# A change to a kernel

A Trainium2 kernel in raw Bass. Each change is traced through the code before it is run; then its result is given, and at the end why.

## The inputs

From the reference program:

~~~python
kernel_name = 'mk_seq_preln_d2_jaxref_r8_a792a7'
~~~

The reference program's inputs, by name, type and shape:

~~~text
L0_attn_x: float32 [16, 256, 128]
L0_attn_time_decay: float32 [128]
L0_attn_time_first: float32 [128]
L0_attn_time_shift: float32 [1, 1, 128]
L0_attn_Wk: float32 [128, 128]
L0_attn_Wv: float32 [128, 128]
L0_attn_Wr: float32 [128, 128]
L0_attn_Wck: float32 [512, 128]
L0_attn_Wcv: float32 [128, 512]
L0_attn_Wcr: float32 [128, 128]
L0_attn_ln1_w: float32 [128]
L0_attn_ln1_b: float32 [128]
L0_attn_ln2_w: float32 [128]
L0_attn_ln2_b: float32 [128]
L0_ffn_w1_w: float32 [512, 128]
L0_ffn_w1_s: float32 [512]
L0_ffn_w2_w: float32 [512, 128]
L0_ffn_w2_s: float32 [512]
L0_ffn_h1_w: float32 [512, 512]
L0_ffn_h1_s: float32 [512]
L0_ffn_h2_w: float32 [512, 512]
L0_ffn_h2_s: float32 [512]
L0_ffn_w3_w: float32 [128, 512]
L0_ffn_w3_s: float32 [128]
L1_attn_Wq: float32 [128, 1024]
L1_attn_Wk: float32 [128, 1024]
L1_attn_Wv: float32 [128, 1024]
L1_attn_Wo: float32 [1024, 128]
L1_attn_bo: float32 [128]
L1_ffn_Wqkv: float32 [6, 128, 3072]
L1_ffn_q_scale: float32 [6, 64]
L1_ffn_k_scale: float32 [6, 64]
L1_ffn_Wo: float32 [6, 1024, 128]
L1_ffn_ln_g: float32 [6, 128]
L1_ffn_ln_b: float32 [6, 128]
L1_ffn_W1: float32 [6, 128, 682]
L1_ffn_b1: float32 [6, 682]
L1_ffn_W2: float32 [6, 341, 128]
L1_ffn_b2: float32 [6, 128]
~~~

## The kernel

This version passes the check below. Parts that the changes do not touch are left out, as marked.

~~~python
import concourse.bass as bass
from concourse import mybir
from contextlib import ExitStack
F32 = mybir.dt.float32
F32R = mybir.dt.float32r
BF16 = mybir.dt.bfloat16
ACT = mybir.ActivationFunctionType
ALU = mybir.AluOpType
AXX = mybir.AxisListType.X
P = 128
C = 128
SEQS, T = 16, 256
NT = SEQS * T // P
TPS = T // P
H, DH = 16, 64
PAIRS = H // 2
INNER = H * DH
HID = 512
HB = HID // P
LAYERS = 6
WIN = 32
# ... lines 22 to 24 left out
FBLK = [min(P, FF - c * P) for c in range(-(-FF // P))]
EPS = 1e-5
MASKED = -1.0e30
EXP_SET = "natural_log_exp_and_others"
class Chain:
    def __init__(self, eng, sem, per_step, step):
        self.eng, self.sem, self.base, self.per_step, self.n = eng, sem, step * per_step, per_step, 0
    def __call__(self, ins):
        self.n += 1
        ins.then_inc(self.sem, 1)
        self.eng.wait_ge(self.sem, self.base + self.n)
    def put(self, ins):
        self.n += 1
        ins.then_inc(self.sem, 1)
        return self.base + self.n
    def wait(self, count):
        self.eng.wait_ge(self.sem, count)
    def end(self):
        assert self.n == self.per_step, (self.n, self.per_step)
LOADS_A, LOADS_B, LOADS_C, LOADS_CONST, CONSTS = 3, 4, 5, 10, 7
PHASES = 4
def build(nc, dram, out):
    ctx = ExitStack()
    with ctx:
# ... lines 49 to 54 left out
        x_all = sb("x_all", [P, NT, C])
# ... lines 56 to 67 left out
        m_vo = sb("m_vo", [P, H, C])
        wvt = sb("wvt", [P, PAIRS, C])
        wo = sb("wo", [P, PAIRS, C])
        wqk_stage = sb("wqk_stage", [P, 2 * INNER])
# ... lines 72 to 88 left out
        class Local:
            def __init__(self, at=0, source=None):
                self.at = at
                self.source = arena if source is None else source
            def __call__(self, *shape):
                n = 1
                for s in shape:
                    n *= s
                v = self.source[:, self.at:self.at + n]
                self.at += n
                assert self.at <= ARENA, self.at
                names = " ".join("abcd"[i] for i in range(len(shape)))
                if len(shape) > 1:
                    v = v.rearrange(f"p ({names}) -> p {names}", **{"abcd"[i]: s for i, s in enumerate(shape)})
                return v
# ... lines 104 to 110 left out
        weights.at = weights_c.at
# ... lines 112 to 128 left out
        stored = sem("stored")
# ... lines 130 to 136 left out
        LANES, UT = 2, 4
# ... lines 138 to 140 left out
        la.at = weights.at
# ... lines 142 to 179 left out
        def phase_a_vector_steps(dve, step):
# ... lines 181 to 184 left out
            def stats(src, i):
                for t in range(UT):
                    ins = nc.vector.bn_stats(a_st[i][:, t, :], src(t))
                link(ins)
                nc.vector.memset(a_w[i], 0.0)
                for t in range(UT):
                    ins = nc.vector.bn_aggr(a_mv[i][:, t, :], a_st[i][:, t, :])
                link(ins)
            def normalise(dst, src, i):
                rsqrt_step(link, a_var[i], a_y[i], a_w[i])
                for t in range(UT):
                    last = nc.vector.tensor_scalar(dst[:, t, :], src(t), a_mv[i][:, t, 0:1], a_y[i][:, t:t + 1],
                                                   ALU.subtract, ALU.mult)
                return last
            for i in range(LANES):
                stats(lambda t: tiles(i, t), i)
                nc.vector.tensor_scalar(a_var[i], a_mv[i][:, :, 1], EPS, None, ALU.add).then_inc(a_var1, 1)
            for i in range(LANES):
# ... lines 203 to 205 left out
                nc.vector.tensor_scalar(a_var[i], a_mv[i][:, :, 1], EPS, None, ALU.add).then_inc(a_var2, 1)
            for i in range(LANES):
                dve.wait_ge(a_y2, n + i)
                normalise(a_hn[i], lambda t: a_x1[i][:, t, :], i).then_inc(a_hn_ready, 1)
# ... lines 210 to 214 left out
            for i in range(LANES):
# ... lines 216 to 219 left out
                nc.vector.tensor_tensor(a_g[i], a_m[i][:, :, :T], a_m[i][:, :, 1:], ALU.subtract).then_inc(a_ge_in, 1)
                nc.vector.tensor_tensor(a_ek[i], a_k[i], a_m[i][:, :, 1:], ALU.subtract).then_inc(a_ge_in, 1)
            for i in range(LANES):
                dve.wait_ge(a_ge, n + i)
                for s in range(2):
                    nc.vector.tensor_tensor_scan(a_bs[i][:, s, 1:], a_g[i][:, s, :], a_ek[i][:, s, :], 1.0,
                                                 ALU.mult, ALU.add).then_inc(a_bs_ready, 1)
            for i in range(LANES):
# ... lines 228 to 232 left out
                nc.vector.tensor_scalar(a_e1[i], a_d[i], TF, 0.0, ALU.subtract, ALU.min).then_inc(a_e_in, 1)
                nc.vector.tensor_scalar(a_e2[i], a_d[i], TF, 0.0, ALU.subtract, ALU.max).then_inc(a_e_in, 1)
            for i in range(LANES):
# ... lines 236 to 245 left out
                nc.vector.tensor_tensor(a_x1t[i], a_d[i], a_x1t[i], ALU.add).then_inc(a_xr, 1)
            for i in range(LANES):
                dve.wait_ge(a_tr2, n + i)
                stats(lambda t: bT1[i][:, t * C:(t + 1) * C], i)
                nc.vector.tensor_scalar(a_var[i], a_mv[i][:, :, 1], EPS, None, ALU.add).then_inc(a_var3, 1)
            for i in range(LANES):
                dve.wait_ge(a_y3, n + i)
                normalise(a_hn[i], lambda t: bT1[i][:, t * C:(t + 1) * C], i).then_inc(a_h2n, 1)
# ... lines 254 to 258 left out
            for i in range(LANES):
# ... lines 260 to 263 left out
                nc.vector.tensor_tensor(a_x1t[i], a_x1t[i], a_d[i], ALU.add).then_inc(a_out, 1)
# ... lines 265 to 272 left out
        def phase_a_scalar_steps(act, step):
# ... lines 274 to 300 left out
            for i in range(LANES):
                act.wait_ge(a_bs_ready, 2 * (n + i))
                nc.scalar.activation(a_d[i], a_bs[i][:, :, :T], ACT.Ln).then_inc(a_bb, 1)
# ... lines 304 to 327 left out
        def phase_a_gpsimd_steps(pool, step):
            n = LANES * step + 1
            link = Chain(pool, a_pool_chain, 2 * LANES, step)
            for i in range(LANES):
# ... lines 332 to 335 left out
                nc.gpsimd.tensor_tensor(a_e2[i], a_e2[i], a_v[i], ALU.mult).then_inc(a_den, 1)
# ... lines 337 to 380 left out
        lb.at = weights.at
# ... lines 382 to 403 left out
        b_up, b_silu, b_hid, b_gelu, b_down, b_o_ready, b_ot, b_x_done = (
# ... lines 405 to 419 left out
        def weights_b_low(pool):
            pool.wait_ge(b_w_hi, len(weights_b))
            for hi, lo, full in weights_b:
                nc.gpsimd.tensor_tensor(lo, full, hi.bitcast(F32), ALU.subtract).then_inc(b_w_hi, 1)
# ... lines 424 to 429 left out
        def phase_b_vector(dve):
            link = Chain(dve, b_chain, 5, 0)
            for t in range(NT):
                ins = nc.vector.bn_stats(b_st[:, t, :], x_all[:, t, :])
            link(ins)
            for t in range(NT):
                ins = nc.vector.bn_aggr(b_mv[:, t, :], b_st[:, t, :])
            link(ins)
            nc.vector.tensor_scalar(b_var, b_mv[:, :, 1], EPS, None, ALU.add).then_inc(b_fixed, 1)
# ... lines 439 to 444 left out
            def part(hi, lo, full):
                link(nc.vector.tensor_copy(hi, full))
                nc.vector.tensor_tensor(lo, full, hi.bitcast(F32), ALU.subtract).then_inc(b_part, 1)
# ... lines 448 to 450 left out
            def gated(u, c):
# ... lines 452 to 455 left out
                link(nc.vector.scalar_tensor_tensor(b_sl_full, bank[2 + c % 2][:, :], scale_b(1, c), b_sl[:, c % 2, :],
                                                    ALU.mult, ALU.mult))
                part(b_h[:, 0, c, :], b_h[:, 1, c, :], b_sl_full)
# ... lines 459 to 464 stand in the diff
                for c in range(HB):
                    gated(u, c)
# ... lines 467 to 473 left out
                    split_tokens(u + 1)
                dve.wait_ge(b_ot, u + 1)
# ... lines 476 to 481 stand in the diff
            nc.scalar.activation(b_y, b_var, ACT.Ln).then_inc(b_fixed, 1)
            act.wait_ge(b_fixed, 2)
# ... lines 484 to 506 left out
        def phase_b_tensor(pe):
# ... lines 508 to 518 left out
            for u in range(SB_):
                parts = PARTS_B * u
                pe.wait_ge(b_part, parts + 1)
                for c in range(HB):
                    if c >= 2:
                        pe.wait_ge(b_part, parts + c)
                    for half in range(2):
                        at = half * HID + c * P
# ... lines 527 to 530 left out
                pe.wait_ge(b_x_done, u + 1)
# ... lines 532 to 549 left out
                for t in range(UT):
                    last = nc.tensor.transpose(bank[5][:, t * P:(t + 1) * P], b_o[:, t * P:(t + 1) * P], ident[:, :])
                last.then_inc(b_ot, 1)
        TURNS = PAIRS
# ... lines 554 to 560 stand in the diff
        c_wq, c_wk, c_wv = lc(INNER), lc(INNER), lc(INNER)
        c_qk = [lc(PAIRS, 2, T) for _ in range(2)]
        c_v = [lc(TPS, INNER) for _ in range(2)]
        c_e = lc(2, 2, TPS, T)
        c_pt = lc(2, 2, TPS, T)
        c_ot = [lc(PAIRS, T) for _ in range(2)]
        c_nm, c_sum, c_inv = lc(2, 2, TPS), lc(2, 2, TPS), lc(2, 2, TPS)
        (c_fixed, c_chain, c_rstd, c_turned, c_w_act, c_w_dve, c_xn_ready, c_xtp, c_xt_ready, c_qkp, c_qk_ready, c_vp, c_v_ready,
         c_unit, c_free, c_s, c_max, c_exp, c_recip, c_prob, c_tp, c_pt0, c_pt1, c_pv, c_o_ready, c_x_done) = (
            sem("c_" + s) for s in ("fixed chain rstd turned w_act w_dve xn xtp xt qkp qk vp v unit free s max exp recip prob "
# ... lines 571 to 575 left out
        OUT_TURN, XT_TURN = 1, 6
        def head_products(pe, left, right, ready, done, base, first_bank=5):
            for g in range(4):
                if g >= 2:
                    pe.wait_ge(done, base + g - 1)
# ... lines 581 to 586 left out
        def unit(n, left, t, second):
            index = 0
            for u in range(t + 1):
                if left > 0 and (u < t or second):
                    index += 1
                if u < t and has_second(n, left, u):
                    index += 1
            if isinstance(n, int) and n == 0:
                return index
            return n * UNITS - 1 - (1 if left == 0 else 0) + index
        def has_second(n, left, t):
            if t == OUT_TURN:
                return not (isinstance(n, int) and n == 0)
            return left > 0 and t in V_TURNS or left > 1 and t == XT_TURN
# ... lines 601 to 607 left out
        def sequences_c(eng, turns):
            for s in range(2):
                turns(s, s, 2)
            with eng.Fori(1, SEQS // 2 - 1) as two:
                for s in range(2):
                    turns(two * 2 + s, s, 2)
# ... lines 614 to 626 stand in the diff
            link.end()
            def normalise(m):
                tile = (m & (SEQS - 1)) * TPS
                for t in range(TPS):
                    last = nc.vector.tensor_scalar(
                        c_xn[:, t, :], x_all[:, bass.ds(tile + t, 1), :].rearrange("p a c -> p (a c)"),
                        c_mv[:, bass.ds(tile + t, 1), 0], c_y[:, bass.ds(tile + t, 1)], ALU.subtract, ALU.mult)
                last.then_inc(c_xn_ready, 1)
            def maximum(g, r):
                for hd in range(2):
                    dve.wait_ge(c_s, 2 * g + hd + 1)
                    last = nc.vector.tensor_reduce(out=c_nm[:, r, hd, :], in_=score_bank(r, hd)[:, :].rearrange("p (j k) -> p j k", j=TPS),
                                                   op=ALU.max, axis=AXX, negate=True)
                last.then_inc(c_max, 1)
            def probabilities(g, r):
# ... lines 642 to 644 left out
                for hd in range(2):
                    for j in range(TPS):
                        last = nc.vector.tensor_scalar(c_e[:, r, hd, j, :], c_e[:, r, hd, j, :], c_inv[:, r, hd, j:j + 1], None, ALU.mult)
                last.then_inc(c_prob, 1)
            def read_probabilities(g, r):
                dve.wait_ge(c_tp, 2 * g + 2)
                wait_past(dve, c_pv, g - 1)
                nc.vector.tensor_copy(c_pt[:, r, 1, :, :], prob_bank(1)[:, :].rearrange("p (k q) -> p k q", k=TPS)).then_inc(c_pt1, 1)
# ... lines 653 to 658 stand in the diff
                nc.vector.tensor_tensor(xs, xs, bank[7][:, 0:TPS * C].rearrange("p (j c) -> p j c", j=TPS), ALU.add).then_inc(c_free, 1)
            normalise(0)
            dve.wait_ge(loaded_c, LOADS_C * 16)
            for g in (1, 3, 5):
                _, into, scale = TURNED[g // 2]
                dve.wait_ge(c_turned, g + 1)
                nc.vector.tensor_scalar(into[:, g % 2 * 512:(g % 2 + 1) * 512], bank[g][:, :], scale, None, ALU.mult).then_inc(c_w_dve, 1)
            dve.wait_ge(c_xtp, 1)
            normalise(1)
# ... lines 668 to 673 left out
            def sequence_turns(n, s, left):
                for t in range(TURNS):
                    g = n * TURNS + t
                    read_probabilities(g, t % 2)
                    if left > 0 or t + 1 < TURNS:
                        probabilities(g + 1, (t + 1) % 2)
                    if left > 0 or t + 2 < TURNS:
                        maximum(g + 2, t % 2)
                    if t == OUT_TURN and has_second(n, left, t):
                        residual(n - 1, unit(n, left, t, True))
                    if t in V_TURNS and left > 0:
                        dve.wait_ge(c_unit, unit(n, left, t, True) + 1)
                        read_v(c_v[1 - s], V_TURNS[t], bank[7]).then_inc(c_free, 1)
                    if t == XT_TURN - 3 and left > 1:
                        if isinstance(n, int) and n == 0:
                            dve.wait_ge(c_xtp, 2)
# ... lines 690 to 698 stand in the diff
            act.wait_ge(c_fixed, 2)
            nc.scalar.activation(c_y, c_y, ACT.Exp, scale=-0.5).then_inc(c_rstd, 1)
            def exponentials(g, r):
                act.wait_ge(c_max, g + 1)
                wait_past(act, c_tp, 2 * g - 2)
                for hd in range(2):
                    for j in range(TPS):
# ... lines 706 to 708 left out
            def read_probabilities(g, r):
                act.wait_ge(c_tp, 2 * g + 1)
                wait_past(act, c_pv, g - 1)
                nc.scalar.activation(c_pt[:, r, 0, :, :], prob_bank(0)[:, :].rearrange("p (k q) -> p k q", k=TPS), ACT.Copy)\
# ... lines 713 to 730 left out
            def sequence_turns(n, s, left):
                for t in range(TURNS):
# ... lines 733 to 738 left out
                    if left > 0:
                        act.wait_ge(c_unit, unit(n, left, t, False) + 1)
                        read_qk(c_qk[1 - s], t, bank[7]).then_inc(c_free, 1)
                    if left > 0 or t + 2 < TURNS:
                        exponentials(g + 2, t % 2)
                    if t == XT_TURN and left > 1:
                        act.wait_ge(c_unit, unit(n, left, t, True) + 1)
                        nc.scalar.activation(c_xt[:, s, :], bank[7][:, 0:T], ACT.Copy).then_inc(c_free, 1)
            sequences_c(act, sequence_turns)
            read_outputs(LAST_C - 1, c_ot[1], TURNS - 1)
        def phase_c_tensor(pe):
# ... lines 750 to 825 left out
            def sequence_turns(n, s, left):
                for t in range(TURNS):
# ... lines 828 to 831 left out
                    elif left > 0:
                        pe.wait_ge(c_free, unit(n, left, t + 2 - TURNS, False) + 1)
                        scores(g + 2, t % 2, 1 - s, t + 2 - TURNS)
                    if left > 0:
                        wait_past(pe, c_free, unit(n, left, t, False))
                        queries_keys(bank[7], 1 - s, t).then_inc(c_unit, 1)
                    if t == 0:
                        if isinstance(n, int) and n == 0:
                            pe.wait_ge(c_v_ready, 4)
                        else:
                            pe.wait_ge(c_free, unit(n, left, 0, False))
                    attend(g, t % 2, s, t)
                    if has_second(n, left, t):
                        pe.wait_ge(c_free, unit(n, left, t, True))
# ... lines 846 to 852 left out
            pe.wait_ge(c_free, unit(SEQS - 1, 0, OUT_TURN, True) + 1)
            output(SEQS - 1, 1).then_inc(c_unit, 1)
        ld = Local()
        LAST = LAYERS * SEQS - 1
        TOTAL = LAST + 1
        QUADS = H // 4
        NF = len(FBLK)
        CHUNKS = 8
        KS = 3
        d_xt = [ld(T) for _ in range(3)]
        d_sq = [ld(2, T) for _ in range(4)]
        d_t = [ld(2, 2, T) for _ in range(KS)]
        d_rot = [ld(4, 2, T) for _ in range(2)]
        d_q = ld(2, 4, T)
        d_k = ld(2, 4, 2, WIN + T)
        d_y, d_w = ld(T), ld(T)
        d_rq = ld(NW, WIN)
        d_zh, d_z = z_split[:, 0, :], z_split[:, 1, :]
        d_e = [ld(2 * 2 * QUADS, 2 * WIN) for _ in range(2)]
        d_pt = [ld(2 * 2 * QUADS * 2, WIN) for _ in range(2)]
        d_mx, d_sum, d_inv = ([ld(2 * 2 * QUADS) for _ in range(2)] for _ in range(3))
# ... lines 874 to 884 stand in the diff
         s_xtp, s_xt, s_split, s_proj, s_sq, s_sa, s_xh, s_rp, s_ad, s_sm, s_y, s_r, s_zh, s_z, s_rq, s_R, s_mR, s_dk, s_dq,
         s_s, s_sub, s_rm, s_exp, s_inv, s_prob, s_pt, s_u, s_uev, s_at, s_x2, s_x2p, s_xf, s_mean, s_xsq, s_var,
         d_chain, d_act_chain, s_y2, s_xc, s_xn, s_up, s_gl, s_h, s_ffo, s_x_done, s_m, s_mvo, s_whi, s_wlo, s_tab,
         loaded_qk, loaded_sc, loaded_vo, loaded_w1, loaded_w2) = (
            sem("d_" + s) for s in (
                "sel basep base zk normed zero stats kept "
                "xtp xt split proj sq sa xh rp ad sm y r zh z rq R mR dk dq "
                "s sub rm exp inv prob pt u uev at x2 x2p xf mean xsq var "
                "chain act_chain y2 xc xn up gl h ffo x_done m mvo whi wlo tab "
# ... lines 894 to 900 stand in the diff
            if count >= 1:
                eng.wait_ge(s, count)
        def here(n):
            return 0 <= n <= LAST
        def layer_of(n):
            return n // SEQS
# ... lines 907 to 913 left out
        def tokens(n):
            return slice(n % SEQS * TPS, n % SEQS * TPS + TPS)
        QK_SCALE = 8.0
        def phase_d_constants(pool):
            nc.gpsimd.memset(sel[:, :, :], 0.0).then_inc(s_sel, 1)
            pool.wait_ge(s_sel, 1)
            for m in range(2):
                for r in range(4):
                    at = r * 8 + m * 4
                    nc.gpsimd.memset(sel[r * WIN:(r + 1) * WIN, m, at:at + 4], 1.0).then_inc(s_sel, 1)
            pool.wait_ge(s_sel, 9)
            pool.wait_ge(loaded_const, LOADS_CONST * 16)
            for k in range(4):
                a = 0 if k < 2 else DH // 2
                nc.gpsimd.tensor_copy(base_stage[:, k, :, :, :],
                                      rope[:, :, k, a:a + DH // 2].unsqueeze(2).to_broadcast([P, TPS, 4, DH // 2])).then_inc(s_sel, 1)
        SELS = 13
        def split_high(i):
            m, g = i // 4, i % 4
            at = (1 - m) * INNER + g * 4 * DH
            return (wqk_split[:, i, 0, :, :].rearrange("p h (r f) -> p h r f", r=4),
                    wqk_stage[:, at:at + 4 * DH].rearrange("p (r h f) -> p h r f", r=4, h=2))
        def split_low(pool, l, *chunks):
            for i in chunks:
                pool.wait_ge(s_whi, CHUNKS * l + i + 1)
                hi, staged = split_high(i)
                lo = wqk_split[:, i, 1, :, :].rearrange("p h (r f) -> p h r f", r=4)
                nc.gpsimd.tensor_tensor(lo, staged, hi.bitcast(F32), ALU.subtract).then_inc(s_wlo, 1)
# ... lines 942 to 947 left out
        def phase_d_vector(dve):
# ... lines 949 to 957 left out
            def rotary_products(n, *chunks):
                if not here(n):
                    return
                for i in chunks:
# ... lines 962 to 966 left out
                    nc.vector.tensor_tensor(d_t[c % KS].rearrange("p k h t -> p k (h t)"),
                                            bank[c % 2][:, :].unsqueeze(1).to_broadcast([P, 2, 2 * T]),
                                            tab[:, i // 4, :, :, :].rearrange("p k h t -> p k (h t)"), ALU.mult).then_inc(s_rp, 1)
# ... lines 970 to 974 left out
            def norm_factor(n):
# ... lines 976 to 978 left out
                nc.vector.scalar_tensor_tensor(d_y, d_w, 3.0, d_y, ALU.subtract, ALU.mult).then_inc(s_r, 1)
            def norm_split(n):
# ... lines 981 to 984 left out
                nc.vector.scalar_tensor_tensor(d_z, d_zh.bitcast(F32), odd[:, :], d_y, ALU.mult, ALU.add).then_inc(s_z, 1)
# ... lines 986 to 990 left out
            def scale_keys(n, h):
# ... lines 992 to 994 left out
                dve.wait_ge(s_ad, CHUNKS * n + 2 * h + 2)
                rot = d_rot[0][:, 2 * h:2 * h + 2]
                factor = bank[7][:, :].rearrange("p (g t) -> p g t", g=2).unsqueeze(2).to_broadcast([P, 2, 2, T])
                nc.vector.tensor_tensor(rot, rot, factor, ALU.mult).then_inc(s_mR, 1)
# ... lines 999 to 1025 left out
            def residual(n):
# ... lines 1027 to 1030 left out
                nc.vector.tensor_tensor(xs, xs, bank[6][:, 0:T].rearrange("p (t c) -> p t c", t=TPS), ALU.add).then_inc(s_x2, 1)
# ... lines 1032 to 1041 left out
            def ffn_scale(n):
# ... lines 1043 to 1045 left out
                nc.vector.scalar_tensor_tensor(d_xc, bank[MEAN_BANK][:, 0:T], cols_of(n)[:, 0:1], d_r, ALU.mult, ALU.mult).then_inc(s_xc, 1)
            def ffn_gate(n, c):
# ... lines 1048 to 1050 left out
                dve.wait_ge(s_gl, NF * n + c + 1)
                at_least(dve, s_ffo, n)
                nc.vector.scalar_tensor_tensor(d_h[0:m, c, :], bank[UP_BANK[c]][0:m, T:2 * T], cols_of(n)[0:m, 2 + c:3 + c],
                                               d_gl[0:m, c % 2, :], ALU.add, ALU.mult).then_inc(s_h, 1)
            def ffn_residual(n):
                if not here(n):
                    return
# ... lines 1058 to 1099 stand in the diff
                ffn_gate(f - 4, 0)
                rotary_products(f - 1, 4)
                softmax_maximum(f - 2, 0)
# ... lines 1103 to 1120 left out
                ffn_weight(f - 3)
                softmax_reciprocal(f - 2, 0)
                ffn_factor(f - 3)
# ... lines 1124 to 1138 stand in the diff
                nc.scalar.activation(dst[0:C // 2, :], src[0:C // 2, :], ACT.Copy)
                return nc.scalar.activation(dst[C // 2:C, 1:], src[C // 2:C, 0:T - 1], ACT.Copy)
            def read_tokens(n):
# ... lines 1142 to 1145 left out
                shifted(d_xt[n % 3], bank[6][:, 0:T]).then_inc(s_xt, 1)
            def split_high_tokens(n):
# ... lines 1148 to 1150 left out
                at_least(act, s_proj, CHUNKS * (n - 1))
                nc.scalar.activation(x_split[:, n % 2, 0, :], d_xt[n % 3], ACT.Copy).then_inc(s_xh, 1)
# ... lines 1153 to 1188 left out
            def ffn_tokens(n):
# ... lines 1190 to 1193 left out
                shifted(d_xf, bank[6][:, 0:T]).then_inc(s_xf, 1)
# ... lines 1195 to 1214 left out
            def ffn_gelu(n, c):
# ... lines 1216 to 1218 left out
                act.wait_ge(s_up, NF * n + c + 1)
                at_least(act, s_h, NF * n + c - 1)
                nc.scalar.activation(d_gl[0:m, c % 2, :], bank[UP_BANK[c]][0:m, 0:T], ACT.Gelu,
                                     bias=cols_of(n)[0:m, 2 + NF + c:3 + NF + c]).then_inc(s_gl, 1)
            def weights_high(l, *chunks):
                act.wait_ge(loaded_qk, 16 * (l + 1))
                for i in chunks:
                    at_least(act, s_proj, CHUNKS * (SEQS * l - 1) + i + 1)
                    hi, staged = split_high(i)
                    nc.scalar.activation(hi, staged, ACT.Copy).then_inc(s_whi, 1)
            def tables(l, m):
# ... lines 1230 to 1233 left out
                at_least(act, s_rp, CHUNKS * (SEQS * l - 1) + 4 * m + 4)
                cos, sin = base[:, 1 - m, :], base[:, 3 - m, :]
                x, y, minus_y = (qk_cols[:, c:c + 1] for c in (2 * (1 - m), 2 * (1 - m) + 1, 5 - m))
# ... lines 1237 to 1250 stand in the diff
                nc.scalar.activation(base[:, k, :], bank[k][:, 0:T], ACT.Copy).then_inc(s_base, 1)
            act.wait_ge(s_base, 4)
            act.wait_ge(s_zero, ZEROS)
            for f in range(TURNS_D):
                fresh = here(f) and f % SEQS == 0
                next_fresh = here(f + 1) and (f + 1) % SEQS == 0
# ... lines 1257 to 1293 left out
        def phase_d_gpsimd(pool):
            def rotary_sums(n, *chunks):
                if not here(n):
                    return
                for i in chunks:
# ... lines 1299 to 1303 left out
                    nc.gpsimd.tensor_tensor(d_rot[i // 4][:, i % 4, :, :], t[:, :, 0, :], t[:, :, 1, :], ALU.add).then_inc(s_ad, 1)
            def add_halves(n, *chunks):
                if not here(n):
                    return
                for i in chunks:
                    pool.wait_ge(s_sq, CHUNKS * n + i + 1)
                    sq = d_sq[i % 4]
                    nc.gpsimd.tensor_tensor(sq[:, 0, :], sq[:, 0, :], sq[:, 1, :], ALU.add).then_inc(s_sa, 1)
            def scale_shifted(n, h):
# ... lines 1313 to 1318 left out
                nc.gpsimd.tensor_tensor(e, e, factor.to_broadcast([P, WPT, QUADS, 2 * WIN]), ALU.mult).then_inc(s_rm, 1)
# ... lines 1320 to 1347 left out
        def phase_d_tensor(pe):
            def turn_tokens(n):
                if not here(n):
                    return
                if n < SEQS:
                    pe.wait_ge(s_normed, n + 1)
                else:
                    pe.wait_ge(s_x_done, n - SEQS + 1)
# ... lines 1356 to 1362 left out
            def project(n, *chunks):
                if not here(n):
                    return
                for i in chunks:
                    c = CHUNKS * n + i
                    pe.wait_ge(s_split, n + 1)
                    pe.wait_ge(s_wlo, CHUNKS * layer_of(n) + i + 1)
# ... lines 1370 to 1375 left out
            def sum_squares(n, m):
                if not here(n):
                    return
                pe.wait_ge(s_sa, CHUNKS * n + 4 * m + 4)
# ... lines 1380 to 1394 left out
            def scores(n, h):
# ... lines 1396 to 1400 left out
                for b in range(2):
# ... lines 1402 to 1405 left out
                    for v in range(2):
                        at = (4 * h + 2 * b + v) * WIN
# ... lines 1408 to 1439 left out
            def attention(n, h):
# ... lines 1441 to 1444 left out
                if h == 0:
                    pe.wait_ge(s_xt, min(n + 4, TOTAL))
                    if n + 3 > LAST:
                        pe.wait_ge(s_x_done, n - 1)
                for r in range(QUADS):
                    for z in range(2):
                        for v in range(WPT):
                            at = (v * QUADS + r) * 2 + z
# ... lines 1453 to 1464 left out
            def ffn_mean(n):
# ... lines 1466 to 1470 left out
                else:
                    pe.wait_ge(s_h, NF * n)
                nc.tensor.matmul(bank[MEAN_BANK][:, 0:T], centre_mat[:, :], d_xf, start=True, stop=True).then_inc(s_mean, 1)
# ... lines 1474 to 1478 left out
            def ffn_up(n, c):
# ... lines 1480 to 1485 left out
                if c < 2:
                    pe.wait_ge(s_uev, min(NW * (n + 1) + 7 + c, NW * TOTAL))
                else:
                    pe.wait_ge(s_h, NF * n + 1)
# ... lines 1490 to 1493 left out
            def ffn_down(n):
                if not here(n):
                    return
                pe.wait_ge(s_h, NF * n + NF)
                pe.wait_ge(loaded_w2, 48 * (layer_of(n) + 1))
                pe.wait_ge(s_xf, min(n + 2, TOTAL))
# ... lines 1500 to 1505 left out
            def head_matrices(l, *groups):
                pe.wait_ge(loaded_vo, 32 * (l + 1))
                for g in groups:
# ... lines 1509 to 1513 left out
                    for j in range(4):
                        a = 4 * (g // 2) + j
                        last = nc.tensor.matmul(bank[5 - g % 2][:, j * P:(j + 1) * P], wvt[d:d + DH, a, :], wo[d:d + DH, a, :],
                                                start=True, stop=True)
                    last.then_inc(s_m, 1)
            pe.wait_ge(s_sel, SELS)
            for k in range(4):
                for t in range(TPS):
                    last = nc.tensor.transpose(bank[k][:, t * P:(t + 1) * P], base_stage[:, k, t, :, :].rearrange("p r f -> p (r f)"),
                                               ident[:, :])
                last.then_inc(s_basep, 1)
# ... lines 1525 to 1532 stand in the diff
                scores(f - 2, 0)
                project(f - 1, 5)
# ... lines 1535 to 1541 left out
                if here(f - 2) and (f - 2) % SEQS == 0:
# ... lines 1543 to 1563 left out
        def load_qk(sp, layer):
            at_least(sp, s_wlo, CHUNKS * layer)
            sp.dma_start(wqk_stage[:, :], weights_of("wqk", layer)).then_inc(loaded_qk, 16)
# ... lines 1567 to 1571 left out
        def load_vo(sp, layer):
            at_least(sp, s_m, 4 * layer)
            sp.dma_start(wvt[:, :, :], weights_of("wvt", layer).rearrange("(a p) c -> p a c", p=P)).then_inc(loaded_vo, 16)
            sp.dma_start(wo[:, :, :], weights_of("wo", layer).rearrange("(a p) c -> p a c", p=P)).then_inc(loaded_vo, 16)
# ... lines 1576 to 1586 left out
        def place_keys(sp, n):
            sp.wait_ge(s_mR, 2 * n + 2)
            at_least(sp, s_s, 2 * n)
            for r in range(4):
                for h in range(2):
                    at = r % 2 * DH + h * WIN
                    sp.dma_start(d_k[at:at + WIN, r // 2, :, r % 2, WIN:], d_rot[0][r * WIN:(r + 1) * WIN, :, h, :]).then_inc(s_dk, 16)
        def place_queries(sp, n):
            sp.wait_ge(s_ad, CHUNKS * n + 8)
            at_least(sp, s_s, 2 * n)
            for r in range(4):
                for h in range(2):
                    at = r % 2 * DH + h * WIN
                    sp.dma_start(d_q[at:at + WIN, r // 2, :, :], d_rot[1][r * WIN:(r + 1) * WIN, :, h, :]).then_inc(s_dq, 16)
        block = ctx.enter_context(nc.Block())
        @block.sync
        def _(sp):
            sp.dma_start(x_all[:, 0:NT, :], dram["x"].rearrange("n p c -> p n c")).then_inc(loaded_x, 16)
# ... lines 1605 to 1629 left out
            for g in range(NT // KEEP):
                s = slice(g * KEEP, (g + 1) * KEEP)
                sp.dma_start(out[s].rearrange("n p c -> p n c"), x_all[:, s, :]).then_inc(kept, 16)
            for n in range(TOTAL):
                place_queries(sp, n)
# ... lines 1635 to 1645 stand in the diff
            sp.wait_ge(loaded_vo, 32 * LAYERS)
            sp.wait_ge(loaded_w1, 32 * LAYERS)
            sp.wait_ge(loaded_w2, 48 * LAYERS)
# ... lines 1649 to 1663 stand in the diff
        @block.vector
        def _(dve):
            dve.wait_ge(loaded_const, LOADS_CONST * 16)
            nc.vector.tensor_copy(ident_bf[:, :], ident[:, :]).then_inc(const_ready, 1)
            for t, at, many in ((1, 0, 8), (0, 4, 4)):
                nc.vector.tensor_copy(mask_bf[:, t, at:at + many, :], mask_stage[:, 1, :].unsqueeze(1).to_broadcast([P, many, 2 * WIN]))\
# ... lines 1670 to 1675 left out
            nc.vector.tensor_tensor(centre_mat[:, :], ident[:, :], mean_mat[:, :], ALU.subtract).then_inc(const_ready, 1)
# ... lines 1677 to 1681 left out
            nc.vector.memset(b_w[:, :NT // 2], 0.0).then_inc(b_x_done, 1)
            nc.vector.memset(b_w[:, NT // 2:], 0.0).then_inc(b_down, 1)
            phase_b_vector(dve)
            end_phase(dve, 2)
            phase_c_vector(dve)
# ... lines 1687 to 1693 stand in the diff
            act.wait_ge(const_ready, CONSTS)
            act.wait_ge(loaded_a, LOADS_A * 16)
# ... lines 1696 to 1807 left out
~~~

## The check

Each version is built for the chip and then run in the instruction-level simulator with its race detector on. The run must end, and the outputs must be finite and agree with the reference within bounds. A version can fail by a data race, a semaphore race, a deadlock, NaN or inf, wrong values, a read of memory that it has not written, or a refusal by the build. The simulator fills memory that was never written with NaN and refuses most reads of bytes that still belong to an earlier tile. The race detector takes semaphore waits and drains, with what follows from them, as order. Queue order serves between TensorE's matmuls and transposes, except in the row-tile case below; on another engine it does not order a compute instruction's write after an earlier compute instruction's read, whatever the distance. It also counts as data races, when nothing orders them, two engines on one PSUM bank and 32-partition quadrant, reads included; two matmuls from different row tiles of one tiling mode into one bank and quadrant; and two Pool instructions in which different Q7 cores both read or both write the same 16 partitions, the cores being counted from each operand's start partition. A wait on an engine's compute instruction covers its earlier compute instructions. Most reads of SBUF or PSUM bytes last written under another tensor's name are refused, padding included.

## Change 1, to the kernel above

~~~diff
--- before.py
+++ after.py
@@ -459,6 +459,13 @@
             def hidden(u, layer, c):
                 dve.wait_ge(b_gelu, 2 * HB * u + HB * layer + c + 1)
                 part(b_g[layer][:, 0, c, :], b_g[layer][:, 1, c, :], b_full[:, c, :])
+            def statistics_c(u):
+                dve.wait_ge(b_x_done, u + 2)
+                for t in range(u * UT, (u + 1) * UT):
+                    ins = nc.vector.bn_stats(c_st[:, t, :], x_all[:, t, :])
+                link(ins)
+                for t in range(u * UT, (u + 1) * UT):
+                    nc.vector.bn_aggr(c_mv[:, t, :], c_st[:, t, :])
             normalise_b(0)
             split_tokens(0)
             for u in range(SB_):
@@ -476,6 +483,7 @@
                 xs = x_all[:, u * UT:(u + 1) * UT, :]
                 nc.vector.tensor_tensor(xs, xs, bank[5][:, :].rearrange("p (t c) -> p t c", t=UT), ALU.add)\
                     .then_inc(b_x_done, 1)
+                statistics_c(u)
             dve.wait_ge(b_x_done, SB_ + 1)
         def phase_b_scalar(act):
             act.wait_ge(b_fixed, 1)
@@ -554,7 +562,10 @@
         LAST_C = SEQS * TURNS
         lc = Local()
         lc.at = weights_c.at
-        c_st, c_mv = lc(NT, 6), lc(NT, 2)
+        ahead = Local(0, m_vo[:, :, :].rearrange("p h c -> p (h c)"))
+        c_st, c_mv = ahead(NT, 6), ahead(NT, 2)
+        d_st, d_mv = ahead(NT, 6), ahead(NT, 2)
+        d_var, d_rstd, d_wn = ahead(NT), ahead(NT), ahead(NT)
         c_var, c_y, c_w = lc(NT), lc(NT), lc(NT)
         c_xn = lc(TPS, C)
         c_xt = lc(2, T)
@@ -614,13 +625,7 @@
             for s in range(2):
                 turns(SEQS - 2 + s, s, 1 - s)
         def phase_c_vector(dve):
-            link = Chain(dve, c_chain, 5, 0)
-            for t in range(NT):
-                ins = nc.vector.bn_stats(c_st[:, t, :], x_all[:, t, :])
-            link(ins)
-            for t in range(NT):
-                ins = nc.vector.bn_aggr(c_mv[:, t, :], c_st[:, t, :])
-            link(ins)
+            link = Chain(dve, c_chain, 3, 0)
             nc.vector.tensor_scalar(c_var, c_mv[:, :, 1], EPS, None, ALU.add).then_inc(c_fixed, 1)
             dve.wait_ge(c_rstd, 1)
             rsqrt_step(link, c_var, c_y, c_w)
@@ -653,6 +658,10 @@
             def read_v(into, v, source):
                 k, half = v // 2, v % 2
                 return nc.vector.tensor_copy(into[:, k, half * 512:(half + 1) * 512], source[:, :])
+            def statistics_d(m):
+                for t in range(TPS):
+                    at = bass.ds(m * TPS + t, 1)
+                    nc.vector.bn_stats(d_st[:, at, :].rearrange("p a c -> p (a c)"), x_all[:, at, :].rearrange("p a c -> p (a c)"))
             def residual(n, unit):
                 dve.wait_ge(c_unit, unit + 1)
                 xs = x_all[:, bass.ds(n * TPS, TPS), :]
@@ -690,9 +699,13 @@
                         else:
                             dve.wait_ge(c_unit, unit(n - 1, 2, XT_TURN, True) + 1)
                         normalise(n + 2)
+                    if t == OUT_TURN + 2 and has_second(n, left, OUT_TURN):
+                        dve.wait_ge(c_free, unit(n, left, OUT_TURN, True) + 1)
+                        statistics_d(n - 1)
             sequences_c(dve, sequence_turns)
             residual(SEQS - 1, unit(SEQS - 1, 0, OUT_TURN, True) + 1)
             dve.wait_ge(c_free, unit(SEQS - 1, 0, OUT_TURN, True) + 2)
+            statistics_d(SEQS - 1)
         def phase_c_scalar(act):
             act.wait_ge(c_fixed, 1)
             nc.scalar.activation(c_y, c_var, ACT.Ln).then_inc(c_fixed, 1)
@@ -874,11 +887,7 @@
         d_u = ld(1 + NW, QUADS, C)
         d_xf, d_v, d_r, d_wf, d_xc, d_xn = ld(T), ld(T), ld(T), ld(T), ld(T), ld(T)
         d_gl = ld(2, T)
-        stats = Local()
-        stats.at = ld.at
         d_h = ld(NF, T)
-        d_st, d_mv = stats(NT, 6), stats(NT, 2)
-        d_var, d_rstd, d_wn = stats(NT), stats(NT), stats(NT)
         tab_flat = tab[:, :, :, :, :].rearrange("p m k h t -> p (m k h t)")
         base_stage = tab_flat[:, 4 * TPS * DH:4 * TPS * DH + 4 * TPS * P].rearrange("p (k t r f) -> p k t r f", k=4, t=TPS, r=4)
         (s_sel, s_basep, s_base, s_zk, s_normed, s_zero, s_stats, kept,
@@ -894,7 +903,9 @@
                 "loaded_qk loaded_sc loaded_vo loaded_w1 loaded_w2").split())
         back = [sem(f"d_back{g}") for g in range(4)]
         KEEP = NT // len(back)
-        x_kept = Local()(NT, C)
+        kept_in = wqk_stage[:, :].rearrange("p (g n c) -> p g n c", g=2, c=C)
+        x_kept = [kept_in[:, 0], kept_in[:, 1], wvt[:, :, :], wo[:, :, :]]
+        STORES = ((0, 4), (4, 8), (8, 12), (12, 15), (15, 16))
         ZEROS = 5
         TURNS_D = TOTAL + 4
         def at_least(eng, s, count):
@@ -1058,42 +1069,47 @@
                 dve.wait_ge(s_ffo, n + 1)
                 xs = x_all[:, tokens(n), :]
                 nc.vector.tensor_tensor(xs, xs, bank[6][:, 0:T].rearrange("p (t c) -> p t c", t=TPS), ALU.add).then_inc(s_x_done, 1)
-            for v in (*d_xt, d_xf):
-                nc.vector.memset(v, 0.0).then_inc(s_zero, 1)
+            def normalise(*sequences):
+                for m in sequences:
+                    for t in range(m * TPS, (m + 1) * TPS):
+                        ins = nc.vector.tensor_scalar(x_all[:, t, :], x_all[:, t, :], d_mv[:, t, 0:1], d_rstd[:, t:t + 1],
+                                                      ALU.subtract, ALU.mult)
+                    ins.then_inc(s_normed, 1)
+            def add_kept(g, first, last):
+                dve.wait_ge(s_x_done, SEQS * (LAYERS - 1) + last)
+                dve.wait_ge(back[g], 16)
+                a = slice(first * TPS, last * TPS)
+                b = slice(first * TPS - g * KEEP, last * TPS - g * KEEP)
+                nc.vector.tensor_tensor(x_all[:, a, :], x_all[:, a, :], x_kept[g][:, b, :], ALU.add).then_inc(s_normed, 1)
             for t in range(NT):
-                ins = nc.vector.bn_stats(d_st[:, t, :], x_all[:, t, :])
+                ins = nc.vector.bn_aggr(d_mv[:, t, :], d_st[:, t, :])
             ins.then_inc(s_stats, 1)
             eighth = d_y[:, 0:WIN]
             nc.vector.tensor_reduce(out=eighth, in_=ident[:, :].rearrange("p (e o) -> p e o", o=4), op=ALU.add, axis=AXX).then_inc(s_stats, 1)
-            dve.wait_ge(s_stats, 2)
-            for t in range(NT):
-                ins = nc.vector.bn_aggr(d_mv[:, t, :], d_st[:, t, :])
-            ins.then_inc(s_stats, 1)
+            dve.wait_ge(s_stats, 1)
+            nc.vector.tensor_scalar(d_var, d_mv[:, :, 1], EPS, None, ALU.add).then_inc(s_stats, 1)
             nc.vector.tensor_reduce(out=odd[:, :], in_=ident[:, :].rearrange("p (e o) -> p o e", o=2)[:, 1, :], op=ALU.add, axis=AXX)\
                 .then_inc(s_stats, 1)
-            dve.wait_ge(s_stats, 4)
-            nc.vector.tensor_scalar(d_var, d_mv[:, :, 1], EPS, None, ALU.add).then_inc(s_stats, 1)
+            dve.wait_ge(s_stats, 5)
+            nc.vector.tensor_tensor(d_wn, d_rstd, d_rstd, ALU.mult).then_inc(s_stats, 1)
+            dve.wait_ge(s_stats, 6)
+            nc.vector.scalar_tensor_tensor(d_wn, d_wn, -0.5, d_var, ALU.mult, ALU.mult).then_inc(s_stats, 1)
+            dve.wait_ge(s_stats, 7)
+            nc.vector.scalar_tensor_tensor(d_rstd, d_wn, 1.5, d_rstd, ALU.add, ALU.mult).then_inc(s_stats, 1)
+            for v in (*d_xt, d_xf):
+                nc.vector.memset(v, 0.0).then_inc(s_zero, 1)
+            dve.wait_ge(s_stats, 8)
+            dve.wait_ge(kept, 16 * (NT // KEEP))
+            normalise(0)
+            nc.vector.memset(d_h[:, NF - 1, :], 1.0).then_inc(s_zero, 1)
             nc.vector.tensor_scalar(odd[:, :], odd[:, :], -1.0, None, ALU.mult).then_inc(s_stats, 1)
             for g in range(4):
                 nc.vector.tensor_scalar(sel_r[:, g, :, :].rearrange("p m (r f) -> p m r f", r=4),
                                         eighth[:, 8 * g:8 * g + 8].rearrange("p (r m) -> p m r", m=2).unsqueeze(3).to_broadcast([P, 2, 4, WIN]),
                                         -0.25, None, ALU.mult).then_inc(s_stats, 1)
-            dve.wait_ge(s_stats, 12)
-            nc.vector.tensor_tensor(d_wn, d_rstd, d_rstd, ALU.mult).then_inc(s_stats, 1)
+            normalise(1, 2)
+            dve.wait_ge(s_zero, ZEROS)
             dve.wait_ge(s_stats, 13)
-            nc.vector.scalar_tensor_tensor(d_wn, d_wn, -0.5, d_var, ALU.mult, ALU.mult).then_inc(s_stats, 1)
-            dve.wait_ge(s_stats, 14)
-            nc.vector.scalar_tensor_tensor(d_rstd, d_wn, 1.5, d_rstd, ALU.add, ALU.mult).then_inc(s_stats, 1)
-            dve.wait_ge(s_stats, 15)
-            dve.wait_ge(kept, 16 * (NT // KEEP))
-            for t in range(NT):
-                ins = nc.vector.tensor_scalar(x_all[:, t, :], x_all[:, t, :], d_mv[:, t, 0:1], d_rstd[:, t:t + 1],
-                                              ALU.subtract, ALU.mult)
-                if t % TPS == TPS - 1:
-                    ins.then_inc(s_normed, 1)
-            dve.wait_ge(s_normed, SEQS)
-            nc.vector.memset(d_h[:, NF - 1, :], 1.0).then_inc(s_zero, 1)
-            dve.wait_ge(s_zero, ZEROS)
             for f in range(TURNS_D):
                 turn_probabilities(f - 3, 1)
                 rotary_products(f - 1, 3)
@@ -1124,15 +1140,17 @@
                 ffn_scale(f - 3)
                 softmax_sum(f - 2, 1)
                 softmax_reciprocal(f - 2, 1)
+                if f - 4 == LAST:
+                    add_kept(3, SEQS - 4, SEQS - 1)
                 ffn_residual(f - 4)
                 turn_factors(f - 1)
                 turn_probabilities(f - 2, 0)
-            dve.wait_ge(s_x_done, TOTAL)
-        def add_kept(dve):
-            for g in range(NT // KEEP):
-                dve.wait_ge(back[g], 16)
-                s = slice(g * KEEP, (g + 1) * KEEP)
-                nc.vector.tensor_tensor(x_all[:, s, :], x_all[:, s, :], x_kept[:, s, :], ALU.add).then_inc(s_x_done, 1)
+                if f < 2:
+                    normalise(*range(3 + 6 * f, min(9 + 6 * f, SEQS)))
+                done = f - 4 - SEQS * (LAYERS - 1)
+                if done > 0 and done % 4 == 0:
+                    add_kept(done // 4 - 1, done - 4, done)
+            add_kept(3, SEQS - 1, SEQS)
         def phase_d_scalar(act):
             link = Chain(act, d_act_chain, 0, 0)
             def shifted(dst, src):
@@ -1237,14 +1255,14 @@
                 for (k, h), row, col in (((0, 0), cos, x), ((0, 1), sin, minus_y), ((1, 0), sin, x), ((1, 1), cos, y)):
                     nc.scalar.activation(tab[:, m, k, h, :], row, ACT.Copy, scale=col).then_inc(s_tab, 1)
             def head_matrices(l):
+                act.wait_ge(s_normed, SEQS)
                 for g in range(4):
                     act.wait_ge(s_m, 4 * l + g + 1)
                     into = m_vo[:, :, :].rearrange("p (b j odd) c -> p b odd j c", b=2, odd=2)
                     src = bank[5 - g % 2][:, :].rearrange("p (j c) -> p j c", j=4)
                     nc.scalar.activation(into[:, g // 2, g % 2], src, ACT.Copy).then_inc(s_mvo, 1)
-            act.wait_ge(s_stats, 5)
-            nc.scalar.activation(d_rstd, d_var, ACT.Ln).then_inc(s_stats, 1)
-            act.wait_ge(s_stats, 11)
+            act.wait_ge(s_stats, 3)
+            link(nc.scalar.activation(d_rstd, d_var, ACT.Ln))
             nc.scalar.activation(d_rstd, d_rstd, ACT.Exp, scale=-0.5).then_inc(s_stats, 1)
             for k in range(4):
                 act.wait_ge(s_basep, k + 1)
@@ -1525,8 +1543,9 @@
             pe.wait_ge(s_base, 4)
             pe.wait_ge(s_zero, ZEROS)
             pe.wait_ge(s_zk, 2)
-            pe.wait_ge(s_stats, 15)
             for f in range(TURNS_D):
+                if f == 1:
+                    pe.wait_ge(s_stats, 13)
                 turn_tokens(f)
                 ffn_up(f - 4, 0)
                 ffn_up(f - 4, 1)
@@ -1635,11 +1654,22 @@
                 place_keys(sp, n)
                 if n % SEQS == 2 and n > SEQS:
                     load_w2(sp, layer_of(n))
+                if n == LAST - 8:
+                    sp.wait_ge(s_wlo, CHUNKS * LAYERS)
+                    sp.wait_ge(s_m, 4 * LAYERS)
+                    sp.wait_ge(kept, 16 * (NT // KEEP))
+                    for g in range(NT // KEEP):
+                        s = slice(g * KEEP, (g + 1) * KEEP)
+                        sp.dma_start(x_kept[g], out[s].rearrange("n p c -> p n c")).then_inc(back[g], 16)
                 if n % SEQS == 4 and layer_of(n) + 1 < LAYERS:
                     load_vo(sp, layer_of(n) + 1)
                     load_qk(sp, layer_of(n) + 1)
                     load_scales(sp, layer_of(n) + 1)
                     load_w1(sp, layer_of(n) + 1)
+            for i, (first, last) in enumerate(STORES):
+                s = slice(first * TPS, last * TPS)
+                sp.wait_ge(s_normed, SEQS + i + 1)
+                sp.dma_start(out[s].rearrange("n p c -> p n c"), x_all[:, s, :]).then_inc(stored, 16)
             sp.wait_ge(loaded_x, 16)
             sp.wait_ge(loaded_qk, 16 * LAYERS)
             sp.wait_ge(loaded_sc, 64 * LAYERS)
@@ -1649,15 +1679,7 @@
             sp.wait_ge(s_dk, 128 * TOTAL)
             sp.wait_ge(s_dq, 128 * TOTAL)
             sp.wait_ge(phase_end, 4 * PHASES)
-            sp.wait_ge(kept, 16 * (NT // KEEP))
-            for g in range(NT // KEEP):
-                s = slice(g * KEEP, (g + 1) * KEEP)
-                sp.dma_start(x_kept[:, s, :], out[s].rearrange("n p c -> p n c")).then_inc(back[g], 16)
-            for g in range(NT // KEEP):
-                s = slice(g * KEEP, (g + 1) * KEEP)
-                sp.wait_ge(s_x_done, TOTAL + g + 1)
-                sp.dma_start(out[s].rearrange("n p c -> p n c"), x_all[:, s, :]).then_inc(stored, 16)
-            sp.wait_ge(stored, 16 * (NT // KEEP))
+            sp.wait_ge(stored, 16 * len(STORES))
             sp.wait_ge(loaded_a, LOADS_A * 16)
             sp.wait_ge(loaded_b, LOADS_B * 16)
             sp.wait_ge(loaded_c, LOADS_C * 16)
@@ -1687,7 +1709,6 @@
             end_phase(dve, 3)
             phase_d_vector(dve)
             end_phase(dve, 4)
-            add_kept(dve)
         @block.scalar
         def _(act):
             nc.scalar.preload_act_table_set(EXP_SET)
~~~

### Trace

1. Hunks in order.
   - Phase B gains `statistics_c(u)`: b_x_done, b_chain, c_st, c_mv.
   - c_st, c_mv, d_st, d_mv, d_var, d_rstd and d_wn move into m_vo through `ahead`.
   - Phase C drops its statistics; its chain length goes from 5 to 3.
   - `statistics_d` is added in phase C, gated on c_free.
   - The arena copies of the phase D statistics go away; x_kept becomes views of wqk_stage, wvt and wo; STORES appears.
   - The phase D vector prologue is renumbered on s_stats, and normalise is spread over s_normed.
   - add_kept moves into the turn loop.
   - Scalar: head_matrices waits s_normed; Ln uses link.
   - Tensor: the s_stats wait moves to f == 1.
   - SP: the back loads come at n == LAST - 8, and the stores before the final waits.

2. Space in m_vo: 2048 columns. The views take 192+64+192+64+32*3 = 608. They are disjoint, and the phase D arena keeps d_h at the same offset. Lines that could place something else in m_vo during phases B and C are left out; every printed use of it is in head_matrices of phase D.

3. Phase B: is x_all final when `bn_stats` reads it? The memset brings b_x_done to 1, and the residual of unit u brings it to u+2. The wait is `b_x_done, u + 2`, so unit 0 waits 2 and the last waits SB_+1. `link(ins)` completes the last bn_stats of four before the bn_aggr reads. The chain counts itself, and `part` already links past 5, so the length check cannot follow these calls. Closed.

4. Who orders the last bn_aggr before phase C reads c_mv? It has no increment, and the later b_x_done wait is met earlier. Between them stands `end_phase(dve, 2)`, whose body is left out. The same holds for `statistics_d(SEQS - 1)` before `end_phase(dve, 3)` and the phase D bn_aggr. The Trainium skill's VectorE page says the pipeline flush alone does not make a same-engine read-after-write safe, so a drain there matters. The printed lines neither show nor exclude it; this stays the main uncertainty.

5. Phase C chain: two removed links leave those of rsqrt_step. The former 5 minus 2 is 3, so `link.end()` holds.

6. statistics_d for n = 0: has_second is false, so nothing is read. For n = 1..15, residual(n-1) at t=1 uses unit U and increments c_free. At t=3 the wait is c_free >= U+1. Can another increment supply it? Bank 7 units are serialised by PE waits on c_free, and the old tail pairs unit+1 with c_free unit+2, the same convention. Sequences 0..14 are covered in the loop and 15 at the tail. The tail keeps its c_free wait before `statistics_d(SEQS - 1)`. The dynamic index `n - 1` matches residual's, and `normalise(n + 2)` only reads x_all.

7. s_stats by hand: bn_aggr 1, eighth 2, d_var 3, odd 4 on vector; Exp 5 on scalar. Scalar waits 3, which needs d_var, and the first four increments all come from one in-order engine. Vector's wait for 5 needs Exp, since only five increments can have been made. Then d_wn is 6, the product 7, d_rstd 8, each with a wait between. odd negation is 9 and four sel_r writes end at 13. Ln to Exp is ordered by `link`, whose chain has base 0 and counts itself.

8. s_zero: three d_xt, d_xf and d_h give 5 = ZEROS. Vector waits both 5 and 13 before the loop, so eighth inside d_y is finished with before d_y is reused. PE enters f=0 with turn_tokens(0), gated by s_normed >= 1, which follows s_stats 8. The printed consumers of factors are for sequence f-1, first real at f=1, where PE waits 13.

9. s_normed: normalise(0), then (1, 2), gives 3. Turn 0 does range(3,9), reaching 9; turn 1 does range(9,16), reaching 16. turn_tokens(2) needs 3, turn_tokens(3) needs 4, turn_tokens(9) needs 10. All are available from earlier vector turns. The first ffn_residual is at f=4. The kept stores are waited for before the first in-place write.

10. Does scalar overwrite d_mv or d_rstd in m_vo too early? head_matrices first waits s_normed >= 16, and a wait on that instruction covers all normalise reads. Could this deadlock? Vector reaches 16 at the end of turn 1. PE's printed condition `(f - 2) % SEQS == 0` places its omitted block at f=2, consistent with scores on f-2. The scalar call line is left out; in the same turn 2 it waits on completed vector work without a cycle.

11. Back loads at n = 87. wqk_stage is free at s_wlo 48, and the low split follows the high one. wvt and wo are free at s_m 24; `kept` 64 orders the DRAM reads after the writes. Shapes: 2048 columns are 2 by 8 by 128, and wvt and wo are 8 by 128, each matching KEEP = 8 tiles.

12. Can add_kept block SP? done = 4 at f=88, where vector waits back[0]. SP must first pass place_queries(87) and place_keys(87), which want s_ad 704, s_mR 176 and s_s 174. Work on 87 belongs to turn 88: in turn 89 softmax_maximum(87, 0) comes near the start and already needs the scores, with no key scaling printed ahead of it. s_s 174 is scores of 86, consumed by softmax_sum(f-2, 1) earlier in turn 88. add_kept stands after these, so there is no cycle.

13. Final additions: f=88, 92, 96 make s_normed 17, 18, 19 for sequences 0-4, 4-8, 8-12, waiting s_x_done 84, 88, 92. At f=99, `f - 4 == LAST`, so sequences 12-15 wait s_x_done 95, reached at f=98, and give 20. The last waits 96 and gives 21. Slices of x_kept[3] are 0:6 and 6:8. Five stores wait 17..21 and `stored` ends at 80 = 16*5. Each group is added once, after its final residual.

14. The riskiest new accesses are the unsignalled statistics that end phases B and C, resting on the unseen end_phase. Next is m_vo's overwrite, closed by `act.wait_ge(s_normed, SEQS)`. All printed counts and slices agree, and no certain failure was found. The forecast is a pass, with a data race as the leftover possibility.

Verdict before the run: it passes the check (chance of passing: 73 in 100).

### Result

The version deadlocked.

~~~text
DeadlockException: Deadlock detected!
simulate(): machine quiescent with 37 timeline(s) still parked — deadlock:
  Core 0: DVE waits for ACT, ACT waits for DVE.
  The program has branches, so an instruction said to be still to come may never run.
  Core 0: DVE is stuck at I-4653 (EventSemaphore, just before kernel.py:978): d_sq (Sem201) is 16 and must be >= 17. ACT I-14041 (Activation, kernel.py:1184) would add 1, but comes 6 instructions after I-14031, where ACT is stuck; 751 more instructions would add to it.
  Core 0: ACT is stuck at I-14031 (EventSemaphore, just before kernel.py:1263)
~~~

## Trying a fix

DVE is stuck waiting for `d_sq` to reach 17 (it is 16); the ACT instruction that would supply it comes 6 instructions after the one where ACT is stuck. ACT's stop, just before kernel.py:1263, is in `head_matrices`; its semaphore is not printed, but "ACT waits for DVE" fits `act.wait_ge(s_normed, SEQS)`. The prologue normalises sequences 0 to 2. With `min(9 + 6 * f, SEQS)`, turn 0 adds 3 to 8 and turn 1 adds only 9 to 14. `s_normed` stays at 15, not the 16 claimed by step 9, and sequence 15 is never normalised. A repair must supply all 13 remaining sequences by the end of turn 1. Allowing `f < 3` would put the last one behind DVE's likely turn 2 stop, so both ranges need a stride of seven.

~~~diff
--- before.py
+++ after.py
@@ -1147,5 +1147,5 @@
                 turn_probabilities(f - 2, 0)
                 if f < 2:
-                    normalise(*range(3 + 6 * f, min(9 + 6 * f, SEQS)))
+                    normalise(*range(3 + 7 * f, min(10 + 7 * f, SEQS)))
                 done = f - 4 - SEQS * (LAYERS - 1)
                 if done > 0 and done % 4 == 0:
~~~

Turn 0 now normalises 3 to 9 and turn 1 normalises 10 to 15, so `s_normed` reaches 10 and then 16 without a gap or a repeat. ACT's wait can pass, and the final additions bring the count to 17 through 21 as the stores expect. No space or semaphore is added. The remaining risk is a fault hidden until now in the late back loads, `add_kept` or the stores; their printed counts agree, so a pass is likely. Chance of passing: 88 in 100.

The patched version passed the check.

The pass confirms that 16 normalisations by the end of turn 1 free both engines; the patched version was not run on a chip. It cures the fault and gives up nothing of the change. "both ranges need a stride of seven" is false: keeping turn 0 and extending turn 1 to 9 to 15 would do, as would `normalise(1, 2, 3)` with both turns' ranges moved up by one. "by the end of turn 1" is also stricter than needed: increments made in turn 2 ahead of DVE's stop would do. Placing DVE's stop in turn 2 rests on left-out lines.

## Why change 1 failed

The rule is plain counting from the code: a wait needs as many increments as it asks for, all of them reachable without the waiting engine's own later work. Before the change one loop over all NT tiles made the 16 increments ahead of the turns, and `head_matrices` had no wait on s_normed. A chip would hang too, since the increment is absent where the wait needs it.

The trace in hindsight. Step 9 went wrong. It states "turn 1 does range(9,16), reaching 16". The printed bound is `min(9 + 6 * f, SEQS)`, which for f = 1 is min(15, 16) = 15. The cap at SEQS was assumed to bind and the sum was not evaluated; 1 + 2 + 6 + 6 against SEQS = 16 shows the gap before any run.

Step 10 went to the right wait, `act.wait_ge(s_normed, SEQS)`, and asked whether it could deadlock, but answered with the false 16 carried over from step 9. Step 13's values 17 to 21 rest on the same number: with the unpatched ranges they would be 16 to 20, leaving the last store's wait for 21 unmet. Step 14's "All printed counts and slices agree" is false for the same reason. The main doubt of steps 4 and 14, the unsignalled statistics before `end_phase`, is not what failed; the patched version leaves those lines as they are and passed.

To carry over. When a change splits one loop into prologue pieces and per-turn ranges, evaluate each range's bounds with its own index and add the pieces up against the total that other engines wait for. A `min` with the total does not show that the last piece reaches it.
